# Rework of the mixing schedule (nine wide slots, four batches per slot), of the convolution-tap path into DRAM rows, and of the parameter loads

A Trainium2 kernel in raw Bass, reviewed for correctness before it was run.

## The reference

~~~python
import numpy as np
import jax
import jax.numpy as jnp
def _softmax(x, axis=-1):
    return jax.nn.softmax(x, axis=axis)
def _gelu(x):
    return jax.nn.gelu(x, approximate=True)
def _silu(x):
    return jax.nn.silu(x)
def _sigmoid(x):
    return jax.nn.sigmoid(x)
def _layernorm(x, axis=-1, eps=1e-05):
    m = jnp.mean(x, axis=axis, keepdims=True)
    v = jnp.var(x, axis=axis, keepdims=True)
    return (x - m) / jnp.sqrt(v + eps)
def _scatter_add(tgt, idx, src, axis=0):
    return tgt.at[idx].add(src)
def _segment_sum(src, seg, n):
    return jax.ops.segment_sum(src, seg, n)
kernel_name = 'mk_cond_resid_d2_seqx_r2_135c8f'
def setup_inputs(seed: int=0):
    np.random.seed(seed)
    _w = jnp.asarray
    def _rec_inputs():
        import jax
        import jax.numpy as jnp
        _rk = jax.random.key(seed)
        x = -7.109e-05 + 0.9999 * jax.random.normal(jax.random.fold_in(_rk, 1), (64, 128, 2048), jnp.float32)
        _lenS = 128 - jax.random.randint(jax.random.fold_in(_rk, 7), (64,), 0, max(1, 128 // 4) + 1, jnp.int32)
        _lenS2 = 128 - jax.random.randint(jax.random.fold_in(_rk, 8), (64,), 0, max(1, 128 // 4) + 1, jnp.int32)
        itok_B_0_15 = jax.random.randint(jax.random.fold_in(_rk, 11), (64,), 0, 16, jnp.int32)
        itok_B_78_3631 = jax.random.randint(jax.random.fold_in(_rk, 12), (64,), 78, 1816, jnp.int32)
        return (x, itok_B_0_15, itok_B_78_3631)
    x, itok_B_0_15, itok_B_78_3631 = _rec_inputs()
    def _L0_cond_setup():
        import jax, jax.numpy as jnp
        import numpy as np
        B, C, T = (64, 128, 2048)
        S, D = (16, 128)
        key = jax.random.key(seed)
        k1, k2, k3 = jax.random.split(key, 3)
        x = jax.random.normal(k1, (B, C, T), dtype=jnp.float32)
        condition = jax.random.randint(k2, (B,), 0, S, dtype=jnp.int64)
        bound = float(np.sqrt(6.0 / C))
        weights = jax.random.uniform(k3, (S, C, D), dtype=jnp.float32, minval=-bound, maxval=bound)
        return {'x': x, 'condition': condition, 'weights': weights}
    _L0_cond_all = _L0_cond_setup()
    _L0_cond_in = {k: v for k, v in _L0_cond_all.items() if k in ('weights',)}
    del _L0_cond_all
    def _L1_cond_setup():
        import math
        import jax, jax.numpy as jnp
        import numpy as np
        B, H, N, L = (16, 128, 64, 2048)
        DT_MIN, DT_MAX = (0.001, 0.1)
        def _get_kernel(log_dt, C, log_A_real, A_imag, length):
            dt = jnp.exp(log_dt)
            Cc = C[..., 0] + 1j * C[..., 1]
            A = -jnp.exp(log_A_real) + 1j * A_imag
            dtA = A * dt[:, None]
            Ct = Cc * (jnp.exp(dtA) - 1.0) / A
            P = dtA[:, :, None] * jnp.arange(length, dtype=jnp.float32)
            K = 2.0 * jnp.einsum('hn,hnl->hl', Ct, jnp.exp(P)).real
            return K
        key = jax.random.key(seed)
        ks = jax.random.split(key, 5)
        u = jax.random.normal(ks[0], (B, H, L), dtype=jnp.float32)
        log_dt = jax.random.uniform(ks[1], (H,), dtype=jnp.float32) * (math.log(DT_MAX) - math.log(DT_MIN)) + math.log(DT_MIN)
        C = jax.random.normal(ks[2], (H, N, 2), dtype=jnp.float32)
        log_A_real = jnp.log(0.5 * jnp.ones((H, N), dtype=jnp.float32))
        A_imag = math.pi * jnp.broadcast_to(jnp.arange(N, dtype=jnp.float32), (H, N))
        D = jax.random.normal(ks[3], (H,), dtype=jnp.float32)
        length = jax.random.randint(ks[4], (B,), 1, L + 1, dtype=jnp.int32)
        return {'u': u, 'log_dt': log_dt, 'C': C, 'log_A_real': log_A_real, 'A_imag': A_imag, 'D': D, 'length': length}
    _L1_cond_all = _L1_cond_setup()
    _L1_cond_in = {k: v for k, v in _L1_cond_all.items() if k in ('log_dt', 'C', 'log_A_real', 'A_imag', 'D')}
    del _L1_cond_all
    return {'x': x, 'itok_B_0_15': itok_B_0_15, 'itok_B_78_3631': itok_B_78_3631, 'L0_cond_weights': _L0_cond_in['weights'], 'L1_cond_log_dt': _L1_cond_in['log_dt'], 'L1_cond_C': _L1_cond_in['C'], 'L1_cond_log_A_real': _L1_cond_in['log_A_real'], 'L1_cond_A_imag': _L1_cond_in['A_imag'], 'L1_cond_D': _L1_cond_in['D']}
def reference(x, itok_B_0_15, itok_B_78_3631, L0_cond_weights, L1_cond_log_dt, L1_cond_C, L1_cond_log_A_real, L1_cond_A_imag, L1_cond_D):
    import jax
    import jax.numpy as jnp
    def _L0_cond_ref(x, condition, weights):
        import jax, jax.numpy as jnp
        import numpy as np
        B, C, T = (64, 128, 2048)
        S, D = (16, 128)
        W = weights[condition]
        return jnp.einsum('bct,bcd->bdt', x, W)
    def _L1_cond_ref(u, log_dt, C, log_A_real, A_imag, D, length):
        import math
        import jax, jax.numpy as jnp
        import numpy as np
        B, H, N, L = (16, 128, 64, 2048)
        DT_MIN, DT_MAX = (0.001, 0.1)
        def _get_kernel(log_dt, C, log_A_real, A_imag, length):
            dt = jnp.exp(log_dt)
            Cc = C[..., 0] + 1j * C[..., 1]
            A = -jnp.exp(log_A_real) + 1j * A_imag
            dtA = A * dt[:, None]
            Ct = Cc * (jnp.exp(dtA) - 1.0) / A
            P = dtA[:, :, None] * jnp.arange(length, dtype=jnp.float32)
            K = 2.0 * jnp.einsum('hn,hnl->hl', Ct, jnp.exp(P)).real
            return K
        Bq, Hq, Lq = u.shape
        K = _get_kernel(log_dt, C, log_A_real, A_imag, Lq)
        n = 2 * Lq
        kf = jnp.fft.rfft(K, n=n)
        uf = jnp.fft.rfft(u, n=n)
        y = jnp.fft.irfft(uf * kf[None], n=n)[..., :Lq]
        y = y + u * D[:, None]
        mask = (jnp.arange(Lq)[None, :] < length[:, None]).astype(u.dtype)
        return y * mask[:, None, :]
    x = x + _L0_cond_ref(x, itok_B_0_15, L0_cond_weights)
    x = x + _L1_cond_ref(x, L1_cond_log_dt, L1_cond_C, L1_cond_log_A_real, L1_cond_A_imag, L1_cond_D, itok_B_78_3631)
    return x
_drawn_inputs = setup_inputs
def setup_inputs(seed=0):
    import zlib
    import numpy as np
    out = dict(_drawn_inputs(seed))
    spreads = {'L1_cond_log_A_real': (-0.6931471824645996, 0.2)}
    factors = {}
    for name, (base, spread) in spreads.items():
        noise = np.random.default_rng([zlib.crc32(name.encode()), seed]).standard_normal(out[name].shape)
        drawn = base * np.exp(spread * noise) if base else spread * noise
        out[name] = jnp.asarray(drawn.astype(out[name].dtype))
    for name, factor in factors.items():
        out[name] = (out[name] * factor).astype(out[name].dtype)
    return out
~~~

## The kernel before

This version passed the check below.

Parts that the change does not touch are left out, as marked.

~~~python
import math
from contextlib import ExitStack
from typing import NamedTuple
import concourse.bass as bass
from concourse import mybir
F32 = mybir.dt.float32
F16 = mybir.dt.float16
I32 = mybir.dt.int32
U8 = mybir.dt.uint8
ALU = mybir.AluOpType
ACT = mybir.ActivationFunctionType
P = 128
NB, H, T = 64, 128, 2048
NC = 16
NM = 64
Q = 256
NJ = T // Q
HT = H // 2
NS = 9
US = 8.0
KS = 256.0
ROUND = 1.5 * 2.0 ** 23
TWO_PI_HI = 6.28125
TWO_PI_LO = 2 * math.pi - TWO_PI_HI
LN2_HI = 0.693359375
LN2_LO = math.log(2.0) - LN2_HI
KROW = 3 * P
MUL, ADD, SUB = ALU.mult, ALU.add, ALU.subtract
HALF = T // 2
UNIT = 512
TAPS = 29
PIECES = 5
RUNUP = 20
LENGTHS = 8
WAVES = 5
WIDE = 12
H1 = 4 * WIDE
NBW = NB // 2
FIRST = 35
XS, WS, STAGES = 6, 6, 8
MIXED = [3, 3, 3, 3, 2, 3, 3, 3, 2, 3]
LATER = len(MIXED)
QUARTERS = {2: (1, 1, 1, 1, 1, 1, 1, 1), 3: (2, 2, 2, 2, 1, 1, 1, 1)}
TILE = P * UNIT
GS, LS = 8, 4
class Slot(NamedTuple):
    wide: bool
    first: int
    part: int
SLOTS = [Slot(True, 4 * i, 0) for i in range(WIDE)]
for i in range(H // 2 - 2 * WIDE):
    SLOTS.append(Slot(False, H1 + 2 * i, 0))
    if i % 3 == 2 and i // 3 < WIDE:
        SLOTS.append(Slot(True, 4 * (i // 3), 1))
NSL = len(SLOTS)
TABS, PAIR_OF, SLOT_OF = [], [], []
for s, sl in enumerate(SLOTS):
    TABS.append([])
    for k in range(2 if sl.wide else 1):
        TABS[s].append(len(PAIR_OF))
        PAIR_OF.append(sl.first // 2 + k)
        SLOT_OF.append(s)
MADE_AT = [[] for _ in range(NSL + 2)]
for s in range(2, NSL):
    MADE_AT[s - 2 if s <= LATER + 2 else s - 3] += TABS[s]
GT_AT = [t % 2 if t < 2 * WIDE else t % 4 for t in range(len(PAIR_OF))]
TOEP_AT = [t % 4 if s < LATER + 1 else (t - 2 * LATER - 2 + 4) % 8 for t, s in enumerate(SLOT_OF)]
ROW_AT = [s % 3 if s < WIDE else (s - WIDE + 3) % 4 for s in range(NSL)]
X_AT = [n % XS if n <= FIRST else n % (XS // 2) for n in range(NB)]
STAGE_AT = [m % STAGES for m in range(2 * NBW)] + [0, 1, 2, 3, 6, 7] + [m % (STAGES // 2) for m in range(2 * NBW + 6, 2 * NB)]
# ... lines 71 to 74 left out
def quarters(n):
    return [Unit(True, n, q) for q in range(4)]
def turns_of(s):
    return [Unit(False, t, h) for t in TABS[s] for h in range(2)]
UNITS = turns_of(0) + quarters(FIRST)
PROLOGUE = len(UNITS)
UNITS_AT = [[[] for _ in range(8)] for _ in range(NSL + 2)]
# ... lines 82 to 91 left out
UNIT_OF = {unit: u for u, unit in enumerate(UNITS)}
# ... lines 93 to 99 left out
def u_bank_before(s, q):
# ... lines 101 to 103 left out
    return None
def ap(t, offset, dims, parts=P, first=0):
    width = 1
    for n in t.shape[1:]:
        width *= n
    return bass.AP(t, offset + first * width, [[width, parts]] + [list(d) for d in dims])
def build(nc, x, cond, length, w_in, log_dt, c_in, log_a, a_im, d_in, out):
    u_dram = nc.dram_tensor("u_scratch", [H, 2, P, UNIT], F32, kind="Internal")
    k_dram = nc.dram_tensor("k_scratch", [H, 2, KROW], F16, kind="Internal")
    ctx = ExitStack()
    with ctx:
        def sb(name, shape, dt, where=ctx):
            return where.enter_context(nc.sbuf_tensor(name, shape, dt))
        def sem(name):
            return ctx.enter_context(nc.semaphore(name))
# ... lines 119 to 161 left out
        ex_i = sb("ex_i", [P, 2, H], I32, making)
        nat = [sb(f"nat{i}", [P, 2 * P], F32, making) for i in range(3)]
        logs = sb("logs", [P, 2, H], F32, making)
        exps = sb("exps", [P, 2, H], F32, making)
        pw_re, pw_im = (sb(f"pw_{n}", [P, NS, H], F32, making) for n in ("re", "im"))
        making.close()
        tables = ExitStack()
        st_sb = [sb(f"st_sb{i}", [P, 4, 2, 2 * P], F16, tables) for i in range(2)]
        g_x = [sb(f"g_x{i}", [P, 2, Q], F32, tables) for i in range(2)]
        g_y = sb("g_y", [P, 2, Q], F32, tables)
        g_all = sb("g_sb", [P, GS, 2, 2, Q], F16, tables)
        gt_now = sb("gt_sb", [P, 2, 2, 2, 2, P], F16, tables)
        g_sb = [g_all[:, i, :, :, :] for i in range(GS)]
        gt_sb = [gt_now[:, i, :, :, :, :] for i in range(2)] + [gt_later[:, i, :, :, :, :] for i in range(2)]
        lam_sb = [sb(f"lam_sb{i}", [P, 2, 2, 2, NM], F16, tables) for i in range(LS)]
        toep_now = sb("toep", [P, 4, 2, 2, Q], F16, tables)
        toep = [t[:, i, :, :, :] for t in (toep_now, toep_later) for i in range(4)]
        tables.close()
        sb("tables_bytes", [P, 11776], F32)
        shaping = ExitStack()
        k_lhs = sb("k_lhs", [P, H, 16], F32, shaping)
        tmp_t = sb("tmp_t", [P, 256], F32, shaping)
        p2 = sb("p2", [P, NS], F32, shaping)
        quarter_turn = sb("quarter_turn", [P, 1], F32, shaping)
        ai, cr, ci, dec, e_re, omega, cycles, freq = (
            sb(n, [P, H], F32, shaping) for n in ("ai", "cr", "ci", "dec", "e_re", "omega", "cycles", "freq"))
        s_re, s_im, k_a, k_b, c_top = (sb(n, [P, H], F32, shaping) for n in ("s_re", "s_im", "k_a", "k_b", "c_top"))
        k_zero = sb("k_zero", [P, 1], F32, shaping)
        k_head = sb("k_head", [P, 2, P], F16, shaping)
        k_body = [sb(f"k_body{k}", [16, 2, HT, 16], F16, shaping) for k in range(2)]
        shaping.close()
        outs = ExitStack()
        x_t = [sb(f"x_t{i}", [P, 4, UNIT], F16, outs) for i in range(2)]
        o_sb = [sb(f"o_sb{i}", [P, 2, UNIT], F32, outs) for i in range(4)]
        outs.close()
        sb("shaping_bytes", [P, H * 16 + 256 + NS + 1 + 13 * H + 1 + P + 2 * HT * 16], F32)
        bank = ctx.enter_context(nc.psum_tensor("bank", [P, 8, 512], F32))
        s_in = [sem(f"s_in{i}") for i in range(5)]
        s_const, s_tr, s_dve, s_pool = (sem(n) for n in ("s_const", "s_tr", "s_dve", "s_pool"))
        s_turn, s_wave, s_abs = (sem(n) for n in ("s_turn", "s_wave", "s_abs"))
        s_tab, s_msk, s_zero, s_masks = (sem(n) for n in ("s_tab", "s_msk", "s_zero", "s_masks"))
        s_km, s_kh, s_kl, s_kd = (sem(n) for n in ("s_km", "s_kh", "s_kl", "s_kd"))
        s_x = [sem(f"s_x{i}") for i in range(XS)]
        s_w = sem("s_w")
        s_mm, s_mq, s_ev, s_evd = (sem(n) for n in ("s_mm", "s_mq", "s_ev", "s_evd"))
        s_us = [sem(f"s_us{i}") for i in range(STAGES)]
        s_row = [[sem(f"s_row{i}_{p}") for p in range(2)] for i in range(4)]
        s_store = [sem(f"s_store{i}") for i in range(4)]
        s_t = [sem(f"s_t{i}") for i in range(8)]
        s_ut, s_uh, s_ul = (sem(n) for n in ("s_ut", "s_uh", "s_ul"))
        s_gx, s_gs, s_gh, s_g, s_go, s_lam = (
            sem(n) for n in ("s_gx", "s_gs", "s_gh", "s_g", "s_go", "s_lam"))
        s_gt = [sem(f"s_gt{i}") for i in range(4)]
        s_st, s_sth, s_stl = (sem(n) for n in ("s_st", "s_sth", "s_stl"))
        s_xt, s_tz = sem("s_xt"), sem("s_tz")
        s_out, s_y, s_ov = (sem(n) for n in ("s_out", "s_y", "s_ov"))
        block = ctx.enter_context(nc.Block())
        class Chain:
# ... lines 220 to 233 left out
        def batch_mixed(eng, n):
            if n < FIRST:
                eng.wait_ge(s_mm, n + 1)
            else:
                eng.wait_ge(s_mq, UNIT_OF[Unit(True, n, 3)] + 1)
        def evacuated(eng, u):
            if u < 0:
                eng.wait_ge(s_ev, 2 * FIRST)
            elif u % 2 == 0:
                eng.wait_ge(s_ev, 2 * FIRST + u // 2 + 1)
            else:
                eng.wait_ge(s_evd, u // 2 + 1)
# ... lines 246 to 262 left out
        def tab(s, v):
            return (TABS[s][v // 2], v % 2) if SLOTS[s].wide else (TABS[s][0], v // 2)
        def backward(half):
            return half.rearrange("p (b t) -> p b t", t=P)[:, :, ::-1]
        def backward_to(half):
            return half.rearrange("p (b t) -> p b t", t=P)
        def landed_with(t):
# ... lines 270 to 283 left out
        def store_out(eng, s, p, times=range(4)):
# ... lines 285 to 288 left out
            for t in times:
                dst = bass.AP(out.tensor, place(2 * p) + t * UNIT, [[H * T, NBW], [place(1) - place(0), 2], [1, UNIT]])
                eng.dma_start(dst, o_sb[o][t * NBW:(t + 1) * NBW, :, :]).then_inc(s_store[o], 16)
        @block.sync
        def _(sp):
            sp.dma_start(cond_sb[:, :], cond.rearrange("(a b) -> a b", a=1)).then_inc(s_in[3], 16)
            sp.dma_start(w_f[:, :, :], w_in.rearrange("s c d -> c s d")).then_inc(s_in[2], 16)
            def load_x(n):
                last = before(X_AT, n)
                if last is not None:
                    batch_mixed(sp, last)
                sp.dma_start(x_f[X_AT[n]][:, :], x[n, :, :]).then_inc(s_x[X_AT[n]], 16)
            def store_half(n, j):
# ... lines 302 to 307 left out
                dst = bass.AP(u_dram, (n // NBW * P + 2 * j * NBW + n % NBW) * UNIT, [[2 * TILE, H], [NBW * UNIT, 2], [1, UNIT]])
                sp.dma_start(dst, stage[b][:, :].rearrange("p (a t) -> p a t", t=UNIT)).then_inc(s_us[b], 16)
            def load_u(s, p):
                b, last = ROW_AT[s], before(ROW_AT, s)
# ... lines 312 to 317 left out
            def load_toeplitz(s):
                t0, n = TABS[s][0], len(TABS[s])
                together = n == 2 and TOEP_AT[t0] % 4 < 3 and TOEP_AT[t0 + 1] == TOEP_AT[t0] + 1
                for t in [t0] if together else TABS[s]:
                    for r in range(t, t + 1 + together):
                        last = before(TOEP_AT, r)
                        if last is not None:
                            sp.wait_ge(s_out, 4 * (SLOT_OF[last] + 1))
                    b, rows_ = TOEP_AT[t], 4 * (1 + together)
                    src = bass.AP(k_dram, PAIR_OF[t] * (4 * KROW), [[1, P], [KROW, rows_], [1, Q]])
                    to = ap((toep_now, toep_later)[b // 4], b % 4 * 4 * Q, [[Q, rows_], [1, Q]])
                    sp.dma_start(to, src).then_inc(s_t[b], 16)
            def transpose_g(s):
                for t in TABS[s]:
                    b, last = GT_AT[t], before(GT_AT, t)
                    if last is not None:
                        sp.wait_ge(s_st, 7 * SLOT_OF[last] + 1)
                    sp.sem_inc(s_go, 1)
                    sp.wait_ge(s_g, 4 * (t + 1))
                    sp.sem_inc(s_go, 1)
                    for lo in (0, NM):
                        sp.dma_start(gt_sb[b][:, :, :, :, lo:lo + NM].rearrange("p h a b m -> p (h a b) m"),
                                     g_sb[t % GS][NM - lo:P - lo, :, :, :].rearrange("p h a t -> p (h a t)"),
                                     transpose=True).then_inc(s_gt[b], 16)
            load_x(0)
            sp.dma_start(nat[0][:, 0:NM], log_a[:, :]).then_inc(s_in[0], 16)
            sp.dma_start(nat[0][:, NM:P], log_a[:, :]).then_inc(s_in[0], 16)
            sp.dma_start(nat[1][:, 0:NM], a_im[:, :]).then_inc(s_in[0], 16)
            sp.dma_start(nat[1][:, NM:P], a_im[:, :]).then_inc(s_in[0], 16)
            sp.dma_start(nat[2][:, 0:P], c_in.rearrange("h n c -> h (n c)")).then_inc(s_in[0], 16)
            sp.dma_start(nat[2][:, P:2 * P], c_in.rearrange("h n c -> h (n c)")).then_inc(s_in[0], 16)
            sp.dma_start(logs[:, 0, :], log_dt.partition_broadcast(P)).then_inc(s_in[1], 16)
            for n in range(1, XS):
                load_x(n)
            for n in range(FIRST):
                for m in range(XS, NB):
                    if before(X_AT, m) == n - 1:
                        load_x(m)
                if n == LENGTHS:
                    lengths = length.rearrange("(b a) -> b a", a=1)
                    for part in range(2):
                        for j in range(4):
                            sp.dma_start(len_i[j * NBW:(j + 1) * NBW, part:1 + part],
                                         lengths[part * NBW:(part + 1) * NBW, :],
                                         allow_slow_non_contiguous=True).then_inc(s_in[4], 16)
                    sp.dma_start(d_col[:, :], d_in.rearrange("(h a) -> h a", a=1)).then_inc(s_in[4], 16)
                if n == FIRST - 1:
                    stages_landed(sp, range(STAGES), NBW)
                    sp.wait_ge(s_masks, 1)
                    for p in range(2):
                        load_u(0, p)
                for j in range(2):
                    store_half(n, j)
            load_u(1, 0)
            for j in range(2):
                store_half(FIRST, j)
            def mixing_slot(c):
                for k in range(8):
                    if k == 0 and c > 0:
                        load_toeplitz(c)
                    if k == 1:
                        load_u(c + 1, 1)
                        if has(c - 2):
                            store_out(sp, c - 2, 1)
                    if k == 3 and c == 0:
                        sp.wait_ge(s_kd, 80)
                        load_toeplitz(c)
                    if k == 5:
                        if c == 0:
                            stages_landed(sp, (6, 7), NB)
                        load_u(c + 2, 0)
                        if has(c - 1):
                            store_out(sp, c - 1, 0)
                    for u in UNITS_AT[c][k]:
                        n, q = UNITS[u].of, UNITS[u].part
                        if UNITS[u].batch and q == 3 and n + 3 < NB:
                            load_x(n + 3)
                        if UNITS[u].batch and q % 2 == 1:
                            store_half(n, q // 2)
            def slot(c):
                if c < LATER:
                    mixing_slot(c)
                    return
                if c == LATER:
                    load_toeplitz(c)
                    load_u(c + 1, 1)
                    stages_landed(sp, range(STAGES // 2), NB)
                    mixing_over(sp)
                    load_toeplitz(c + 1)
# ... lines 407 to 421 left out
        def _(pool):
# ... lines 423 to 443 left out
            PORTIONS = [(h, z) for h in range(2) for z in range(2)]
            def outer(t):
# ... lines 446 to 448 left out
                for dst, ta, tb in ((g_x[r], a_re, b_re), (g_y, a_imt, b_imt)):
                    for h, z in PORTIONS:
                        o = (2 * PAIR_OF[t] + h) * 16
                        pool.tensor_tensor(out=ap(dst, h * Q + z * P, [[16, 8], [1, 16]]),
                                           in0=ap(ta, o + 8 * z, [[1, 8], [0, 16]]),
                                           in1=ap(tb, o, [[0, 8], [1, 16]]), op=MUL).then_inc(s_gx, 1)
                pool.wait_ge(s_gx, 8 * t + 8)
                for h, z in PORTIONS:
# ... lines 457 to 459 left out
            def outer_lo(t):
                pool.wait_ge(s_gh, t + 1)
                for h, z in PORTIONS:
                    part = slice(z * P, (z + 1) * P)
                    pool.tensor_tensor(out=g_sb[t % GS][:, h, 1, part], in0=g_x[t % 2][:, h, part],
                                       in1=g_sb[t % GS][:, h, 0, part], op=SUB).then_inc(s_g, 1)
            def weights(n):
                sel = pool.value_load(cond_sb[0:1, n:n + 1], min_val=0, max_val=NC - 1)
                if n >= WS:
                    batch_mixed(pool, n - WS)
                pool.tensor_tensor(out=w_buf[n % WS][:, :], in0=ap(w_f, sel * H, [[1, H]]), in1=ident[:, :], op=ADD)\
                    .then_inc(s_w, 1)
            do2 = Chain(pool, s_pool)
            pool.wait_ge(s_in[2], 16)
            pool.wait_ge(s_in[3], 16)
            for n in range(FIRST + 1 + MIXED[0]):
                if n == TAPS + 4:
                    pool.wait_ge(s_tab, 1)
                    for t in st_sb:
                        do2(pool.memset(t[:, :, :, 0:NBW], 0.0))
                    pool.sem_inc(s_zero, 1)
                    for t in TABS[0]:
                        outer(t)
                    for t in TABS[0]:
                        outer_lo(t)
                if n == TAPS + 6:
                    for t in TABS[1]:
                        outer(t)
                if n == TAPS + PIECES + 3:
                    for k in range(2):
                        pool.wait_ge(s_kl, 2 * k + 2)
                        for part in range(2):
                            dst = bass.AP(k_dram, (2 * HT * k + part) * KROW + P, [[16, 16], [2 * KROW, HT], [1, 16]])
                            pool.dma_start(dst, k_body[k][:, part, :, :]).then_inc(s_kd, 16)
                    pool.wait_ge(s_kl, PIECES)
                    pool.dma_start(k_dram.ap()[:, :, 0:P], k_head[:, :, :]).then_inc(s_kd, 16)
                weights(n)
            for t in TABS[1]:
                outer_lo(t)
            def slot(c):
                for t in MADE_AT[c]:
                    outer(t)
                if c + 1 < LATER:
                    n0 = FIRST + 1 + sum(MIXED[:c + 1])
                    for n in range(n0, n0 + MIXED[c + 1]):
                        weights(n)
                for t in MADE_AT[c]:
                    outer_lo(t)
            slots(slot)
        @block.tensor
        def _(pe):
            pe.wait_ge(s_const, 2)
            for _ in range(RUNUP):
                pe.matmul(bank[:, 0, 0:P], ident[:, :], ident[:, :], start=True, stop=True)
            def taps(piece, b):
                if piece == 0:
                    pe.wait_ge(s_tab, 1)
                if piece < PIECES - 1:
                    for h in range(32):
                        last = pe.matmul(bank[0:16, b, h * 16:(h + 1) * 16], k_lhs[:, 32 * piece + h, :],
                                         b_re[:, 32 * piece + h, :], start=True, stop=True)
                else:
                    last = pe.matmul(bank[:, b, 0:1], c_top[:, :], b_re[:, 0, 0:1], start=True, stop=True)
                last.then_inc(s_km, 1)
            def x_loaded(n):
                pe.wait_ge(s_x[X_AT[n]], 16 * (uses(X_AT, n) + 1))
                pe.wait_ge(s_w, n + 1)
            for n in range(FIRST):
                wait(pe, s_ev, 2 * (n - 1))
                if n == 1:
                    pe.wait_ge(s_in[0], 96)
                    srcs = [nat[0][:, 0:P], nat[1][:, 0:P],
                            ap(nat[2], 0, [[P, 2], [2, NM]]), ap(nat[2], 1, [[P, 2], [2, NM]])]
                    for k, src in enumerate(srcs):
                        last = pe.transpose(bank[:, 4 + k, 0:P], src, ident[:, :])
                    last.then_inc(s_tr, 1)
                    pe.wait_ge(s_dve, 4)
                piece = n - TAPS
                if 0 <= piece < PIECES:
                    taps(piece, 4 * (n % 2))
                x_loaded(n)
                for k in (1, 2, 3, 0):
                    if k == 0 and 0 <= piece < PIECES:
                        pe.wait_ge(s_kl, piece + 1)
                    last = pe.matmul(bank[:, 4 * (n % 2) + k, :], w_buf[n % WS][:, :],
                                     x_f[X_AT[n]][:, k * 512:(k + 1) * 512], start=True, stop=True)
                last.then_inc(s_mm, 1)
            def unit(u):
                of, part = UNITS[u].of, UNITS[u].part
                to = bank[:, 6 + u % 2, :]
                if UNITS[u].batch:
                    if part == 0:
                        x_loaded(of)
                    evacuated(pe, u - 2)
                    last = pe.matmul(to, w_buf[of % WS][:, :], x_f[X_AT[of]][:, part * 512:(part + 1) * 512],
                                     start=True, stop=True)
                else:
                    pe.wait_ge(s_g, 4 * (of + 1))
                    evacuated(pe, u - 2)
                    for k in range(4):
                        last = pe.matmul(to[:, k * P:(k + 1) * P], g_sb[of % GS][:, part, k // 2, k % 2 * P:(k % 2 + 1) * P],
                                         swap[:, :, :].rearrange("p a m -> p (a m)"), start=True, stop=True)
                last.then_inc(s_mq, 1)
            def transpose_u(s, k):
# ... lines 564 to 577 left out
            SPLIT = ((0, 0), (1, 0), (0, 1))
            def inputs_to_state(s):
# ... lines 580 to 583 left out
                else:
                    for t in TABS[s]:
                        b = GT_AT[t]
                        pe.wait_ge(s_gt[b], 32 * (GT_AT[2 * WIDE:t].count(b) + 1))
                wait(pe, s_stl, 7 * s)
                n = 1 if SLOTS[s].wide else 2
# ... lines 590 to 597 left out
            def advance(s, j):
                if j == 1:
                    pe.wait_ge(s_lam, TABS[s][-1] + 1)
                pe.wait_ge(s_sth, 7 * s + j)
                pe.wait_ge(s_stl, 7 * s + j)
# ... lines 603 to 611 left out
            def taps_part(s, k, between):
# ... lines 613 to 615 left out
                if k == 0:
                    pe.wait_ge(s_tz, TABS[s][-1] + 1)
                    pe.wait_ge(s_xt, 2 * s + 2)
                if k % 2 == 0:
# ... lines 620 to 653 left out
            for k in range(8, 16):
                transpose_u(0, k)
            pe.wait_ge(s_zero, 1)
            def slot(c):
                def between(k):
                    if has(c + 1):
                        transpose_u(c + 1, k)
                for k in range(8):
# ... lines 662 to 669 left out
                    for u in UNITS_AT[c][k]:
                        unit(u)
                    if has(c) and k >= 2:
                        advance(c, k - 1)
            slots(slot)
        @block.scalar
        def _(act):
            act.wait_ge(s_const, 2)
            act.activation(act_in[:, :], ident[:, 0:1], ACT.Copy)
            def waves_of_turns():
                act.wait_ge(s_turn, 1)
                act.activation(waves[:, 0:NS, :], turns, ACT.Sin, scale=6.283185)
                act.activation(waves[:, 2 * NS, :], waves[:, NS, :], ACT.Sin, scale=3.1415925).then_inc(s_abs, 1)
                act.wait_ge(s_abs, 1)
                act.activation(turns, turns, ACT.Abs).then_inc(s_abs, 1)
                act.wait_ge(s_abs, 2)
                act.activation(turns, turns, ACT.Sin, scale=-6.283185, bias=quarter_turn[:, 0:1])\
                    .then_inc(s_wave, 1)
            def taps_hi(piece, b):
                act.wait_ge(s_km, piece + 1)
                half = slice(32 * (piece % 2), 32 * (piece % 2) + 32)
                act.activation(k_body[piece // 2][:, 0, half, :].rearrange("p h a -> p (h a)"),
                               bank[0:16, b, :], ACT.Copy).then_inc(s_kh, 1)
            def g_hi(t):
                act.wait_ge(s_gs, 4 * t + 4)
                if t >= GS:
                    act.wait_ge(s_out, 4 * (SLOT_OF[t - GS] + 1))
                act.activation(g_sb[t % GS][:, :, 0, :], g_x[t % 2][:, :, :], ACT.Copy).then_inc(s_gh, 1)
            def unit_evac(u):
                to, half = unit_copy(act, u)
                act.activation(to, half, ACT.Copy).then_inc(s_ev, 1)
            act.wait_ge(s_const, 12)
            for n in range(FIRST):
                if TAPS <= n < TAPS + PIECES - 1:
                    taps_hi(n - TAPS, 4 * (n % 2))
                act.wait_ge(s_mm, n + 1)
                for j in range(2):
                    stage_free(act, 2 * n + j)
                    half = bank[:, 4 * (n % 2) + 2 * j:4 * (n % 2) + 2 * j + 2, :]
                    act.activation(backward_to(stage[STAGE_AT[2 * n + j]][:, :]),
                                   backward(half.rearrange("p a t -> p (a t)")), ACT.Copy).then_inc(s_ev, 1)
                if n == WAVES:
                    waves_of_turns()
                if n in (TAPS + 2, TAPS + 3):
                    g_hi(TABS[0][n - TAPS - 2])
            for t in TABS[1]:
                g_hi(t)
            def u_hi(s, q):
                act.wait_ge(s_ut, 4 * s + q + 1)
                if q == 0:
                    wait(act, s_out, 4 * (s - 2))
                act.activation(u_t[s % 3][:, q, 0, :], bank[:, u_bank(s, q), :], ACT.Copy, scale=US).then_inc(s_uh, 1)
            def fold_toeplitz(s):
                for t in TABS[s]:
                    b = TOEP_AT[t]
                    if landed_with(t) == t:
                        act.wait_ge(s_t[b], 16 * (sum(landed_with(r) == r and TOEP_AT[r] == b for r in range(t)) + 1))
                    act.activation(toep[b][0:NM, :, :, 0:NM].rearrange("p h a t -> p (h a) t"),
                                   toep[b][NM:P, :, :, 0:NM].rearrange("p h a t -> p (h a) t"), ACT.Copy)\
                        .then_inc(s_tz, 1)
            def state_hi(s, j):
                act.wait_ge(s_st, 7 * s + j)
                if j == 1:
                    wait(act, s_out, 4 * (s - 1))
                act.activation(state(s, 0, j), new_state(j), ACT.Copy).then_inc(s_sth, 1)
            def out_evac(s, v):
                o = 2 * (s % 2) + v // 2
# ... lines 737 to 772 left out
        def _(dve):
# ... lines 774 to 800 left out
            for k, t in enumerate((ai, cr, ci)):
                do(dve.tensor_copy(t[:, :], bank[:, 5 + k, 0:P]))
            dve.wait_ge(s_in[1], 16)
            exponential(exps[:, :, :], logs[:, :, :], *(t[:, :, :] for t in ex), ex_i[:, :, :])
            dt, om, cy, f = exps[:, 0, :], omega[:, :], cycles[:, :], freq[:, :]
# ... lines 806 to 905 left out
            do(dve.memset(b_imt[NM:P, :, 0:1], -1.0))
            def product(dst, p1, f1, p2_, f2, op, z0, z, hn):
                for h0 in range(0, H, hn):
                    def v(t, o):
# ... lines 910 to 916 left out
            for re, im, s0 in ((b_re, b_imt, 0), (a_re, a_imt, 4)):
                for lv in range(4):
                    z, fr, fi = 1 << lv, (pw_re, (s0 + lv) * H), (pw_im, (s0 + lv) * H)
                    hn = min(H, 256 // z)
                    product(re, re, fr, im, fi, SUB, z, z, hn)
                    product(im, re, fi, im, fr, ADD, z, z, hn)
            product(k_lhs, a_re, (k_a, 0), a_imt, (k_b, 0), ADD, 0, 16, 16)
            for lo, re_at, im_at, sg in ((0, 0, 1, 1.0), (NM, 1, 0, -1.0)):
                part = slice(lo, lo + NM)
                for at, t, s in ((re_at, pw_re, 1.0), (im_at, pw_im, sg)):
                    hi = ap(lam_v, at, [[4, H]], NM, lo)
                    ts(hi, t[part, NS - 1, :], s, None, MUL)
                    stt(ap(lam_v, 2 + at, [[4, H]], NM, lo), t[part, NS - 1, :], s, hi, MUL, SUB)
            dve.sem_inc(s_tab, 1)
            dve.wait_ge(s_in[4], 16 * 9)
            ts(d_col[:, :], d_col[:, :], KS, KS, MUL, ADD)
            dve.wait_ge(s_msk, 1)
            ts(row_p[:, :], row_i[:, :], HALF + UNIT, None, ALU.bitwise_and)
            do(dve.tensor_copy(row_f[:, :], row_p[:, :]))
            for part in range(2):
                do(dve.tensor_copy(len_f[:, part:part + 1], len_i[:, part:part + 1]))
                tt(len_f[:, part:part + 1], len_f[:, part:part + 1], row_f[:, :], SUB)
                for g in range(2):
                    ts(len_f[:, 3:4], len_f[:, part:part + 1], float(-g * Q), None, ADD)
                    ts(mask[:, part, g * Q:(g + 1) * Q], mask_i[:, :], len_f[:, 3:4], None, ALU.is_ge)
            dve.sem_inc(s_masks, 1)
            for piece in range(PIECES - 1):
                dve.wait_ge(s_kh, piece + 1)
                half = slice(32 * (piece % 2), 32 * (piece % 2) + 32)
                dve.tensor_tensor(out=k_body[piece // 2][:, 1, half, :].rearrange("p h a -> p (h a)"),
                                  in0=bank[0:16, 4 * ((TAPS + piece) % 2), :],
                                  in1=k_body[piece // 2][:, 0, half, :].rearrange("p h a -> p (h a)"), op=SUB)\
                    .then_inc(s_kl, 1)
            do(dve.memset(k_head[:, :, :], 0.0))
            dve.wait_ge(s_km, PIECES)
            tt(k_zero[:, 0:1], bank[:, 4 * ((TAPS + PIECES - 1) % 2), 0:1], d_col[:, :], ADD)
            do(dve.tensor_copy(k_head[:, 0, P - 1:P], k_zero[:, 0:1]))
            tt(k_head[:, 1, P - 1:P], k_zero[:, 0:1], k_head[:, 0, P - 1:P], SUB)
            dve.sem_inc(s_kl, 1)
            def unit_evac(u):
                to, half = unit_copy(dve, u)
                dve.tensor_copy(to, half).then_inc(s_evd, 1)
            def make_lambda(s):
                for t in TABS[s]:
                    if t >= LS:
                        dve.wait_ge(s_st, 7 * (SLOT_OF[t - LS] + 1))
                    dve.tensor_tensor(out=ap(lam_sb[t % LS], 0, [[P, 4], [NM, 2], [1, NM]]),
                                      in0=ap(eyes, 0, [[0, 4], [NM, 2], [1, NM]]),
                                      in1=ap(lam_v, 8 * PAIR_OF[t], [[2, 4], [1, 2], [0, NM]]), op=MUL).then_inc(s_lam, 1)
            def u_lo(s, q):
                dve.wait_ge(s_uh, 4 * s + q + 1)
                t = u_t[s % 3]
                dve.scalar_tensor_tensor(out=t[:, q, 1, :], in0=bank[:, u_bank(s, q), :], scalar=US,
                                         in1=t[:, q, 0, :], op0=MUL, op1=SUB).then_inc(s_ul, 1)
            def state_lo(s, j):
                dve.wait_ge(s_sth, 7 * s + j)
                dve.tensor_tensor(out=state(s, 1, j), in0=new_state(j), in1=state(s, 0, j), op=SUB).then_inc(s_stl, 1)
            def first_half(s, part):
                if part == 0:
                    dve.wait_ge(s_ul, 4 * s + 4)
                    wait(dve, s_out, 4 * (s - 1))
                    if s < 2:
                        dve.wait_ge(s_kd, 80)
                to = slice(NM, P) if part == 0 else slice(0, NM)
                dve.tensor_copy(x_t[s % 2][to, :, :], u_t[s % 3][NM:P, :, part, :]).then_inc(s_xt, 1)
            def overlay(s, v):
                dve.wait_ge(s_y, 4 * s + v + 1)
                at = 4 * (s % 2) + v
                dve.memset(pad[0:1, at:at + 1], 0.0)
                where = mask[:, batches(s, v), :]
                dve.copy_predicated(o_sb[2 * (s % 2) + v // 2][:, v % 2, :].rearrange("p (b t) -> p b t", t=P),
                                    where.rearrange("p (b t) -> p b t", t=P),
# ... lines 989 to 991 left out
                unit_evac(u)
            u_lo(0, 0)
            u_lo(0, 1)
            unit_evac(PROLOGUE - 1)
            u_lo(0, 2)
            def slot(c):
                steps = [(0.0, "s", c - 1, 7), (0.1, "u", c, 3), (0.2, "o", c - 2, 3), (2.0, "u", c + 1, 0),
                         (2.1, "o", c - 1, 0), (2.6, "s", c, 1), (2.7, "x", c, 0), (3.0, "s", c, 2), (3.1, "x", c, 1),
                         (4.0, "s", c, 3), (4.1, "u", c + 1, 1), (5.0, "s", c, 4),
                         (5.1 if c > LATER else 4.2, "o", c - 1, 1), (5.2, "l", c + 1, 0), (6.0, "s", c, 5),
                         (6.1, "u", c + 1, 2), (7.0, "s", c, 6), (7.1 if c > LATER else 6.3, "o", c - 1, 2)]
                steps += [(k + 0.95, "m", u, 0) for k in range(8) for u in UNITS_AT[c][k] if u % 2 == 1]
                for _, what, of, k in sorted(steps, key=lambda step: step[0]):
                    if what == "m":
                        unit_evac(of)
                    elif has(of):
                        if what == "s":
                            state_lo(of, k)
                        elif what == "u":
                            u_lo(of, k)
                        elif what == "x":
                            first_half(of, k)
                        elif what == "o":
                            overlay(of, k)
                        else:
                            make_lambda(of)
            slots(slot)
_INS = ["x", "itok_B_0_15", "itok_B_78_3631", "L0_cond_weights", "L1_cond_log_dt", "L1_cond_C",
        "L1_cond_log_A_real", "L1_cond_A_imag", "L1_cond_D"]
def kernel(**inputs):
# ... lines 1022 to 1027 left out
    for name in _INS:
        a = _np.ascontiguousarray(inputs[name])
        arrays[f"in_{name}"] = a
        args.append(nc.dram_tensor(f"in_{name}", a.shape, _mybir.dt.from_np(a.dtype), kind="ExternalInput").ap())
    shape = arrays["in_x"].shape
    args.append(nc.dram_tensor("out_0", shape, _mybir.dt.float32, kind="ExternalOutput").ap())
# ... lines 1034 to 1037 left out
~~~

## The change

The change shortens the mixing phase to seven slots of four batches each, with nine wide slots and eight weight buffers. The 256 convolution taps per head are now collected in fp32, transposed on the PE so that heads lie on partitions, split there into fp16 high and low parts, and written to `k_scratch` by one contiguous DMA instead of five scattered ones. The duplicated halves of the parameter tiles come from on-chip copies rather than second loads. Some x loads, table splits and lambda builds move to better moments.

~~~diff
--- before.py
+++ after.py
@@ -28,20 +28,20 @@
 MUL, ADD, SUB = ALU.mult, ALU.add, ALU.subtract
 HALF = T // 2
 UNIT = 512
 TAPS = 29
-PIECES = 5
+PIECES = 6
 RUNUP = 20
 LENGTHS = 8
 WAVES = 5
-WIDE = 12
+WIDE = 9
 H1 = 4 * WIDE
 NBW = NB // 2
 FIRST = 35
-XS, WS, STAGES = 6, 6, 8
-MIXED = [3, 3, 3, 3, 2, 3, 3, 3, 2, 3]
+XS, WS, STAGES = 6, 8, 8
+MIXED = [4] * 7
 LATER = len(MIXED)
-QUARTERS = {2: (1, 1, 1, 1, 1, 1, 1, 1), 3: (2, 2, 2, 2, 1, 1, 1, 1)}
+QUARTERS = {4: (2, 2, 2, 2, 2, 2, 2, 2)}
 TILE = P * UNIT
 GS, LS = 8, 4
 class Slot(NamedTuple):
     wide: bool
@@ -49,10 +49,10 @@
     part: int
 SLOTS = [Slot(True, 4 * i, 0) for i in range(WIDE)]
 for i in range(H // 2 - 2 * WIDE):
     SLOTS.append(Slot(False, H1 + 2 * i, 0))
-    if i % 3 == 2 and i // 3 < WIDE:
-        SLOTS.append(Slot(True, 4 * (i // 3), 1))
+    if i % 5 == 4 and i // 5 < WIDE:
+        SLOTS.append(Slot(True, 4 * (i // 5), 1))
 NSL = len(SLOTS)
 TABS, PAIR_OF, SLOT_OF = [], [], []
 for s, sl in enumerate(SLOTS):
     TABS.append([])
@@ -182,25 +182,28 @@
         k_lhs = sb("k_lhs", [P, H, 16], F32, shaping)
         tmp_t = sb("tmp_t", [P, 256], F32, shaping)
         p2 = sb("p2", [P, NS], F32, shaping)
         quarter_turn = sb("quarter_turn", [P, 1], F32, shaping)
-        ai, cr, ci, dec, e_re, omega, cycles, freq = (
-            sb(n, [P, H], F32, shaping) for n in ("ai", "cr", "ci", "dec", "e_re", "omega", "cycles", "freq"))
+        natural = ExitStack()
+        ai, cr, ci = (sb(n, [P, H], F32, natural) for n in ("ai", "cr", "ci"))
+        natural.close()
+        k_rows = sb("k_rows", [P, 2, KROW], F16, shaping)
+        dec, e_re, omega, cycles, freq = (
+            sb(n, [P, H], F32, shaping) for n in ("dec", "e_re", "omega", "cycles", "freq"))
         s_re, s_im, k_a, k_b, c_top = (sb(n, [P, H], F32, shaping) for n in ("s_re", "s_im", "k_a", "k_b", "c_top"))
         k_zero = sb("k_zero", [P, 1], F32, shaping)
-        k_head = sb("k_head", [P, 2, P], F16, shaping)
-        k_body = [sb(f"k_body{k}", [16, 2, HT, 16], F16, shaping) for k in range(2)]
+        k_taps = sb("k_taps", [16, H, 16], F32, shaping)
         shaping.close()
         outs = ExitStack()
         x_t = [sb(f"x_t{i}", [P, 4, UNIT], F16, outs) for i in range(2)]
         o_sb = [sb(f"o_sb{i}", [P, 2, UNIT], F32, outs) for i in range(4)]
         outs.close()
-        sb("shaping_bytes", [P, H * 16 + 256 + NS + 1 + 13 * H + 1 + P + 2 * HT * 16], F32)
+        sb("shaping_bytes", [P, H * 16 + 256 + NS + 1 + 13 * H + 1 + H * 16], F32)
         bank = ctx.enter_context(nc.psum_tensor("bank", [P, 8, 512], F32))
         s_in = [sem(f"s_in{i}") for i in range(5)]
         s_const, s_tr, s_dve, s_pool = (sem(n) for n in ("s_const", "s_tr", "s_dve", "s_pool"))
         s_turn, s_wave, s_abs = (sem(n) for n in ("s_turn", "s_wave", "s_abs"))
-        s_tab, s_msk, s_zero, s_masks = (sem(n) for n in ("s_tab", "s_msk", "s_zero", "s_masks"))
+        s_tab, s_msk, s_zero, s_masks, s_nat = (sem(n) for n in ("s_tab", "s_msk", "s_zero", "s_masks", "s_nat"))
         s_km, s_kh, s_kl, s_kd = (sem(n) for n in ("s_km", "s_kh", "s_kl", "s_kd"))
         s_x = [sem(f"s_x{i}") for i in range(XS)]
         s_w = sem("s_w")
         s_mm, s_mq, s_ev, s_evd = (sem(n) for n in ("s_mm", "s_mq", "s_ev", "s_evd"))
@@ -340,18 +343,15 @@
                                      g_sb[t % GS][NM - lo:P - lo, :, :, :].rearrange("p h a t -> p (h a t)"),
                                      transpose=True).then_inc(s_gt[b], 16)
             load_x(0)
             sp.dma_start(nat[0][:, 0:NM], log_a[:, :]).then_inc(s_in[0], 16)
-            sp.dma_start(nat[0][:, NM:P], log_a[:, :]).then_inc(s_in[0], 16)
             sp.dma_start(nat[1][:, 0:NM], a_im[:, :]).then_inc(s_in[0], 16)
-            sp.dma_start(nat[1][:, NM:P], a_im[:, :]).then_inc(s_in[0], 16)
             sp.dma_start(nat[2][:, 0:P], c_in.rearrange("h n c -> h (n c)")).then_inc(s_in[0], 16)
-            sp.dma_start(nat[2][:, P:2 * P], c_in.rearrange("h n c -> h (n c)")).then_inc(s_in[0], 16)
             sp.dma_start(logs[:, 0, :], log_dt.partition_broadcast(P)).then_inc(s_in[1], 16)
             for n in range(1, XS):
                 load_x(n)
             for n in range(FIRST):
-                for m in range(XS, NB):
+                for m in range(XS, FIRST + 1):
                     if before(X_AT, m) == n - 1:
                         load_x(m)
                 if n == LENGTHS:
                     lengths = length.rearrange("(b a) -> b a", a=1)
@@ -365,11 +365,14 @@
                     stages_landed(sp, range(STAGES), NBW)
                     sp.wait_ge(s_masks, 1)
                     for p in range(2):
                         load_u(0, p)
+                    load_x(FIRST + 1)
+                    load_x(FIRST + 2)
                 for j in range(2):
                     store_half(n, j)
             load_u(1, 0)
+            load_x(FIRST + 3)
             for j in range(2):
                 store_half(FIRST, j)
             def mixing_slot(c):
                 for k in range(8):
@@ -379,9 +382,9 @@
                         load_u(c + 1, 1)
                         if has(c - 2):
                             store_out(sp, c - 2, 1)
                     if k == 3 and c == 0:
-                        sp.wait_ge(s_kd, 80)
+                        sp.wait_ge(s_kd, 16)
                         load_toeplitz(c)
                     if k == 5:
                         if c == 0:
                             stages_landed(sp, (6, 7), NB)
@@ -485,16 +488,16 @@
                 if n == TAPS + 6:
                     for t in TABS[1]:
                         outer(t)
                 if n == TAPS + PIECES + 3:
-                    for k in range(2):
-                        pool.wait_ge(s_kl, 2 * k + 2)
-                        for part in range(2):
-                            dst = bass.AP(k_dram, (2 * HT * k + part) * KROW + P, [[16, 16], [2 * KROW, HT], [1, 16]])
-                            pool.dma_start(dst, k_body[k][:, part, :, :]).then_inc(s_kd, 16)
-                    pool.wait_ge(s_kl, PIECES)
-                    pool.dma_start(k_dram.ap()[:, :, 0:P], k_head[:, :, :]).then_inc(s_kd, 16)
+                    pool.wait_ge(s_kl, 2)
+                    pool.dma_start(k_dram.ap().rearrange("h a t -> h (a t)"),
+                                   k_rows[:, :, :].rearrange("p a t -> p (a t)")).then_inc(s_kd, 16)
                 weights(n)
+                if n == 0:
+                    pool.wait_ge(s_in[0], 48)
+                    for k, columns in enumerate((NM, NM, P)):
+                        pool.tensor_copy(nat[k][:, columns:2 * columns], nat[k][:, 0:columns]).then_inc(s_nat, 1)
             for t in TABS[1]:
                 outer_lo(t)
             def slot(c):
                 for t in MADE_AT[c]:
@@ -513,22 +516,31 @@
                 pe.matmul(bank[:, 0, 0:P], ident[:, :], ident[:, :], start=True, stop=True)
             def taps(piece, b):
                 if piece == 0:
                     pe.wait_ge(s_tab, 1)
-                if piece < PIECES - 1:
+                if piece < PIECES - 2:
                     for h in range(32):
                         last = pe.matmul(bank[0:16, b, h * 16:(h + 1) * 16], k_lhs[:, 32 * piece + h, :],
                                          b_re[:, 32 * piece + h, :], start=True, stop=True)
+                elif piece == PIECES - 2:
+                    last = pe.matmul(bank[:, b, 0:1], c_top[:, :], b_re[:, 0, 0:1], start=True, stop=True)
                 else:
-                    last = pe.matmul(bank[:, b, 0:1], c_top[:, :], b_re[:, 0, 0:1], start=True, stop=True)
+                    pe.wait_ge(s_kh, PIECES - 2)
+                    for z in range(16):
+                        last = pe.transpose(bank[:, b, z * 16:(z + 1) * 16], ap(k_taps, z, [[16, H]], 16), ident[0:16, 0:16])
                 last.then_inc(s_km, 1)
+            def taps_read(piece):
+                if piece < PIECES - 2:
+                    pe.wait_ge(s_kh, piece + 1)
+                else:
+                    pe.wait_ge(s_kl, piece - PIECES + 3)
             def x_loaded(n):
                 pe.wait_ge(s_x[X_AT[n]], 16 * (uses(X_AT, n) + 1))
                 pe.wait_ge(s_w, n + 1)
             for n in range(FIRST):
                 wait(pe, s_ev, 2 * (n - 1))
                 if n == 1:
-                    pe.wait_ge(s_in[0], 96)
+                    pe.wait_ge(s_nat, 3)
                     srcs = [nat[0][:, 0:P], nat[1][:, 0:P],
                             ap(nat[2], 0, [[P, 2], [2, NM]]), ap(nat[2], 1, [[P, 2], [2, NM]])]
                     for k, src in enumerate(srcs):
                         last = pe.transpose(bank[:, 4 + k, 0:P], src, ident[:, :])
@@ -539,9 +551,9 @@
                     taps(piece, 4 * (n % 2))
                 x_loaded(n)
                 for k in (1, 2, 3, 0):
                     if k == 0 and 0 <= piece < PIECES:
-                        pe.wait_ge(s_kl, piece + 1)
+                        taps_read(piece)
                     last = pe.matmul(bank[:, 4 * (n % 2) + k, :], w_buf[n % WS][:, :],
                                      x_f[X_AT[n]][:, k * 512:(k + 1) * 512], start=True, stop=True)
                 last.then_inc(s_mm, 1)
             def unit(u):
@@ -686,11 +698,14 @@
                 act.activation(turns, turns, ACT.Sin, scale=-6.283185, bias=quarter_turn[:, 0:1])\
                     .then_inc(s_wave, 1)
             def taps_hi(piece, b):
                 act.wait_ge(s_km, piece + 1)
-                half = slice(32 * (piece % 2), 32 * (piece % 2) + 32)
-                act.activation(k_body[piece // 2][:, 0, half, :].rearrange("p h a -> p (h a)"),
-                               bank[0:16, b, :], ACT.Copy).then_inc(s_kh, 1)
+                if piece < PIECES - 2:
+                    act.activation(k_taps[:, 32 * piece:32 * piece + 32, :].rearrange("p h a -> p (h a)"),
+                                   bank[0:16, b, :], ACT.Copy).then_inc(s_kh, 1)
+                elif piece == PIECES - 1:
+                    act.activation(ap(k_rows, P, [[16, 16], [1, 16]]), ap(bank, b * 512, [[1, 16], [16, 16]]), ACT.Copy)\
+                        .then_inc(s_kh, 1)
             def g_hi(t):
                 act.wait_ge(s_gs, 4 * t + 4)
                 if t >= GS:
                     act.wait_ge(s_out, 4 * (SLOT_OF[t - GS] + 1))
@@ -699,9 +714,9 @@
                 to, half = unit_copy(act, u)
                 act.activation(to, half, ACT.Copy).then_inc(s_ev, 1)
             act.wait_ge(s_const, 12)
             for n in range(FIRST):
-                if TAPS <= n < TAPS + PIECES - 1:
+                if TAPS <= n < TAPS + PIECES:
                     taps_hi(n - TAPS, 4 * (n % 2))
                 act.wait_ge(s_mm, n + 1)
                 for j in range(2):
                     stage_free(act, 2 * n + j)
@@ -709,10 +724,10 @@
                     act.activation(backward_to(stage[STAGE_AT[2 * n + j]][:, :]),
                                    backward(half.rearrange("p a t -> p (a t)")), ACT.Copy).then_inc(s_ev, 1)
                 if n == WAVES:
                     waves_of_turns()
-                if n in (TAPS + 2, TAPS + 3):
-                    g_hi(TABS[0][n - TAPS - 2])
+                if n in (TAPS, TAPS + 1):
+                    g_hi(TABS[0][n - TAPS])
             for t in TABS[1]:
                 g_hi(t)
             def u_hi(s, q):
                 act.wait_ge(s_ut, 4 * s + q + 1)
@@ -939,20 +954,18 @@
                 for g in range(2):
                     ts(len_f[:, 3:4], len_f[:, part:part + 1], float(-g * Q), None, ADD)
                     ts(mask[:, part, g * Q:(g + 1) * Q], mask_i[:, :], len_f[:, 3:4], None, ALU.is_ge)
             dve.sem_inc(s_masks, 1)
-            for piece in range(PIECES - 1):
-                dve.wait_ge(s_kh, piece + 1)
-                half = slice(32 * (piece % 2), 32 * (piece % 2) + 32)
-                dve.tensor_tensor(out=k_body[piece // 2][:, 1, half, :].rearrange("p h a -> p (h a)"),
-                                  in0=bank[0:16, 4 * ((TAPS + piece) % 2), :],
-                                  in1=k_body[piece // 2][:, 0, half, :].rearrange("p h a -> p (h a)"), op=SUB)\
-                    .then_inc(s_kl, 1)
-            do(dve.memset(k_head[:, :, :], 0.0))
-            dve.wait_ge(s_km, PIECES)
-            tt(k_zero[:, 0:1], bank[:, 4 * ((TAPS + PIECES - 1) % 2), 0:1], d_col[:, :], ADD)
-            do(dve.tensor_copy(k_head[:, 0, P - 1:P], k_zero[:, 0:1]))
-            tt(k_head[:, 1, P - 1:P], k_zero[:, 0:1], k_head[:, 0, P - 1:P], SUB)
+            do(dve.memset(k_rows[:, :, 0:P - 1], 0.0))
+            dve.wait_ge(s_km, PIECES - 1)
+            tt(k_zero[:, 0:1], bank[:, 4 * ((TAPS + PIECES - 2) % 2), 0:1], d_col[:, :], ADD)
+            do(dve.tensor_copy(k_rows[:, 0, P - 1:P], k_zero[:, 0:1]))
+            tt(k_rows[:, 1, P - 1:P], k_zero[:, 0:1], k_rows[:, 0, P - 1:P], SUB)
+            dve.sem_inc(s_kl, 1)
+            dve.wait_ge(s_kh, PIECES - 1)
+            tt(ap(k_rows, KROW + P, [[16, 16], [1, 16]]),
+               ap(bank, 4 * ((TAPS + PIECES - 1) % 2) * 512, [[1, 16], [16, 16]]),
+               ap(k_rows, P, [[16, 16], [1, 16]]), SUB)
             dve.sem_inc(s_kl, 1)
             def unit_evac(u):
                 to, half = unit_copy(dve, u)
                 dve.tensor_copy(to, half).then_inc(s_evd, 1)
@@ -975,9 +988,9 @@
                 if part == 0:
                     dve.wait_ge(s_ul, 4 * s + 4)
                     wait(dve, s_out, 4 * (s - 1))
                     if s < 2:
-                        dve.wait_ge(s_kd, 80)
+                        dve.wait_ge(s_kd, 16)
                 to = slice(NM, P) if part == 0 else slice(0, NM)
                 dve.tensor_copy(x_t[s % 2][to, :, :], u_t[s % 3][NM:P, :, part, :]).then_inc(s_xt, 1)
             def overlay(s, v):
                 dve.wait_ge(s_y, 4 * s + v + 1)
@@ -997,10 +1010,14 @@
             def slot(c):
                 steps = [(0.0, "s", c - 1, 7), (0.1, "u", c, 3), (0.2, "o", c - 2, 3), (2.0, "u", c + 1, 0),
                          (2.1, "o", c - 1, 0), (2.6, "s", c, 1), (2.7, "x", c, 0), (3.0, "s", c, 2), (3.1, "x", c, 1),
                          (4.0, "s", c, 3), (4.1, "u", c + 1, 1), (5.0, "s", c, 4),
-                         (5.1 if c > LATER else 4.2, "o", c - 1, 1), (5.2, "l", c + 1, 0), (6.0, "s", c, 5),
+                         (5.1 if c > LATER else 4.2, "o", c - 1, 1), (6.0, "s", c, 5),
                          (6.1, "u", c + 1, 2), (7.0, "s", c, 6), (7.1 if c > LATER else 6.3, "o", c - 1, 2)]
+                if c < LATER:
+                    steps.append((5.2, "l", c + 1, 0))
+                elif c > LATER:
+                    steps.append((0.15, "l", c, 0))
                 steps += [(k + 0.95, "m", u, 0) for k in range(8) for u in UNITS_AT[c][k] if u % 2 == 1]
                 for _, what, of, k in sorted(steps, key=lambda step: step[0]):
                     if what == "m":
                         unit_evac(of)
~~~

## The check

The check is the build for the chip, then a run in the instruction-level simulator with its race detector on. The run must end, and the outputs must be finite and agree with the reference within bounds. The ways it can end:

A. it passes
B. a data race: two accesses to the same memory (SBUF, PSUM or DRAM) that nothing orders, a PSUM bank conflict among them
C. a semaphore race: a wait that different increments can meet, or an increment or clear that is not ordered with a wait and can change what the wait sees
D. deadlock or hang: instructions wait on each other for ever, whether the build finds the cycle, the simulator stops, or the run times out
E. NaN or inf turns up in an output or on the way
F. wrong values: finite, but they differ from the reference by more than the check allows
G. a read of memory that was never written or still holds another tile's data, or an access out of bounds
H. the build refuses the kernel: no space, an operand or instruction that the hardware rules do not allow, or a check of the builder such as low-precision accumulation
I. the chip stops the program with an error

## The review, before the run

**Constants.** `FIRST + 1 + 4*7 = 64 = NB`. There are 9 wide slots, 46 narrow ones and 9 inserted wide ones (i = 4, 9, …, 44), so NSL stays 64. `WIDE = LATER + 2` still holds (9 = 7 + 2; before, 12 = 10 + 2). Mixing slots therefore load only part-0 wide rows, up to slot 8. `WIDE % 3 == 0` keeps `ROW_AT` continuous: slot 8 takes row 2, slot 9 row 3, slot 10 row 0. `TOEP_AT` gives slot 7 buffers 2,3 and slot 8 buffers 4,5, loaded after `mixing_over(sp)`.

**`GT_AT`.** Table 18 now takes buffer 2 (`gt_later`), where the old first transposed table took buffer 0. placeholder That call precedes any `transpose_g` in program order, so this is safe if `gt_later` lies over mixing buffers.

**Tap banks.** Piece p runs at n = 29 + p, the last at n = 34, in bank `4 * (n % 2)`.
- Pieces 0–3: ACT copies to `k_taps`, and PE waits for `s_kh` ≥ p + 1 before reusing the bank.
- Piece 4: DVE reads bank 4 after `s_km` ≥ 5, and PE waits for `s_kl` ≥ 1.
- Piece 5: PE waits for `s_kh` ≥ 4, transposes into bank 0, and ACT reads at `s_km` ≥ 6. DVE reads after `s_kh` ≥ 5, and PE waits for `s_kl` ≥ 2.

ACT increments `s_kh` exactly 5 times. No two engines share a bank at any moment.

**Layout.** Transpose z puts `k_taps[p, h, z]` at column `z*16 + p` of partition h. The read `[[1, 16], [16, 16]]` yields tap 16p + z, the same order as the old DMA. The identity slice is 16×16 for 16 input partitions.

**`k_rows` coverage.** The memset covers columns 0–126 of both parts, column 127 is written for both, and ACT and DVE write 128–383. No byte goes to DRAM unwritten.

**Aliasing.** `k_rows` is 1536 B, exactly `ai`, `cr`, `ci`. In the code shown those belong to the DVE phase before `s_tab`. ACT's write follows through `s_tab`, PE and `s_km`. `o_sb` reuses this space only after `s_kd` ≥ 16, and one DMA gives 16. The `outs` group is 6144 words and `shaping_bytes` only 6027, but no SBUF tensor is allocated afterwards.

**Parameter loads.** Three DMAs give 48, the Pool waits for 48 and makes three copies, and PE waits for `s_nat` ≥ 3. The order is complete.

**Waits that could cycle.**
- ACT's `g_hi(0)` at n = 29 needs Pool to reach n = 33. `weights(32)` needs only batch 24 mixed.
- `outer_lo(1)` needs ACT at n = 30, whose weights already exist.
- The Pool DMA at n = 38 lies inside `range(40)` and needs only PE at n = 34.
- `weights(43)` waits for batch 35, and slot 1's waits for slot 0's batches.

**x loads.** Batches 36–38 move behind `load_u`. Their previous users are 30, 31 and 32, and `batch_mixed` still guards them. From 39 on, `load_x(n + 3)` follows batch n.

**Lambda.** Slots 1–7 are made in slots 0–6, slot 8 in slot 8 at 0.15, and so on. `s_lam` stays in table order. `advance(s, 1)` comes at k = 2, after DVE's 0.15, and reuse waits for `s_st`.

**Units.** A slot now has 16 quarters and 4 turns, so some k must hold three units. PE then waits inside one k for the evacuation of unit u before issuing u + 2. DVE evacuates at k + 0.95, and its earlier steps in that k need only PE work issued before the units. ACT's order is in omitted lines. A copy of the state that the same k's `advance` makes, placed there before the evacuation, could now deadlock. PE issues units before `advance`, so the opposite order is the natural one.

**Least trust.** The three-unit steps against ACT's unseen order come first. Next is SBUF space: if `w_buf` sits outside an overlay, two more buffers add 1 KiB, while the final region's peak shrinks by only 128 B.

**Numerics.** The high and low parts come from the same fp32 values through an fp32 transpose, so nothing material changes.

Chances: A 68, B 6, C 2, D 9, E 1, F 4, G 3, H 6, I 1.

Forecast: A

## The result

The version passed the check. It also gave the right result on a Trainium2 chip.

## Which parts matter

Each of these was run through the same check:

- the change without its part at lines 344 to 372 (from `sp.dma_start(nat[0][:, NM:P], log_a[:, :]).then_inc(s_in[0], 16)`) of the kernel before: failed with a semaphore race ("SemaphoreRace: Pool (I-2016) waits for semaphore $100 s_in0 >= 48, which can be met by SP (I-55) (incremented it to 16), SP (I-56) (incremented it to 32), SP (I-57) (incremented it to 48) and also by SP (I-58) (incremented it to 64), SP (I-59) (incremented it to 80), SP (I-60) (incremented it to 96): on hardware the wait may pass after either.")

## Why

The version passed, so nothing below explains a fault. It says what holds the risky places together. One run with a part left out bears on one of them.

**Parameter loads.** Three DMAs now add to `s_in[0]`, the Pool waits for `pool.wait_ge(s_in[0], 48)`, and three copies raise `s_nat` for `pe.wait_ge(s_nat, 3)`. Here 48 is the whole of what is ever added, so the wait means that all three loads have landed. With lines 344 to 372 left as before, six DMAs add to the same semaphore. The tool then reported that the wait for 48 "can be met by" the increments of several DMAs: "on hardware the wait may pass after either". The wait and the deletion of the three duplicate loads must therefore change together.

**Tap banks.** With `TAPS = 29`, piece p runs at n = 29 + p.
- Piece 4 (n = 33) uses bank 4, where only the DVE reads the tap result. PE overwrites it after `s_kl` ≥ 1.
- Piece 5 (n = 34) uses bank 0. ACT reads it after `s_km` ≥ 6 and the DVE after `dve.wait_ge(s_kh, PIECES - 1)`. PE overwrites it after `s_kl` ≥ 2.

ACT raises `s_kh` for pieces 0 to 3 and for piece 5, five times in all. If piece 4 also raised it, the DVE's wait for 5 could pass before ACT had read bank 0 and written `k_rows` (not run).

**Row layout.** Transpose z leaves tap 16p + z at column 16z + p. Both readers use `[[1, 16], [16, 16]]`, which restores the order. A straight read would give finite wrong taps (not run). `dve.memset(k_rows[:, :, 0:P - 1], 0.0)` and the two writes at column 127 complete the head. Without the memset, the DMA would read old bytes from among `ai`, `cr` and `ci`, over which `k_rows` lies (not run).

**DRAM rows.** One DMA now raises `s_kd`, and both waits fell from 80 to 16. A wait left at 80 would never be met (not run).

**Loads of x.** The early loop stops at `range(XS, FIRST + 1)`. Batches 36, 37 and 38 are loaded once each by the three new calls, and 39 to 63 by `load_x(n + 3)`. With the old bound kept beside the new calls, 36 to 38 would be loaded twice. The `s_x` counts that PE waits for would then be reached by the wrong loads (not run: the run above put the old bound back without the new calls).

**Slot counts.** `FIRST + 1 + 4 * 7` is 64. At `c == LATER` (7), `load_u(c + 1, 1)` comes before `stages_landed(sp, range(STAGES // 2), NB)`, so slot 8 must need only the first 32 batches. `WIDE = 9` makes it a part-0 wide slot. With `WIDE = 8` it would be a narrow slot, loaded before the late batches are known to have landed (not run; the body of `load_u` is left out above).

**Lambda.** Slots 0 to 6 build tables for 1 to 7. Slot 7 builds none, and later slots build their own at 0.15, ahead of `advance(c, 1)` at k = 2.

**Not settled.** ACT's order inside a slot and the placing of `w_buf` and `gt_later` are in lines left out. The pass shows that they fit, not by what margin. Only the load part was run separately.

## On a chip

The version also gave the right result on a Trainium2 chip, so nothing is left open about whether it can run there. A simulator pass and a right result on the chip do not measure the margins in time, and no timing is shown.

## The review in hindsight

The forecast was right. It rested in good part on counting the changed semaphores to their ends: five `s_kh`, two `s_kl`, 16 on `s_kd`, and 48 on `s_in[0]` with "Three DMAs give 48, the Pool waits for 48". The run with the old loads put back confirms that this equality carries the order, since six increments turn the same wait into a race. The review closed the place correctly, without saying what a larger total would do.

The place it trusted least, three units in one step, held. Its doubt there rested on ACT's order in omitted lines and was stated as such. There is no real flaw.

## What to carry to other kernels

When several DMAs in flight at once share one semaphore, a wait for a part of their total does not say which of them have landed. The Trainium skill's page "DMA: Bandwidth & Descriptors" says completion is not first in, first out, and the run with six loads against a wait for 48 was reported as exactly that race. So when a change removes or adds DMAs, recount the full total on their semaphore and compare it with every wait. Where the wait is meant to cover all of them, the two must be equal.
